# A change to a kernel

A Trainium2 kernel in raw Bass. Each change is traced through the code before it is run; then its result is given, and at the end why.

## The inputs

The reference program's inputs, by name, type and shape:

~~~text
x: float32 [3125, 256]
src: int32 [50000]
dst: int32 [50000]
edge_attr_128: float32 [50000, 128]
edge_attr_16: float32 [50000, 16]
edge_attr_64: float32 [50000, 64]
edge_weight1: float32 [50000, 1]
L0_gnn_W_in2f: float32 [256, 256]
L0_gnn_Wf1: float32 [64, 256]
L0_gnn_bf1: float32 [256]
L0_gnn_Wf2: float32 [256, 256]
L0_gnn_bf2: float32 [256]
L0_gnn_Wo1: float32 [256, 256]
L0_gnn_bo1: float32 [256]
L0_gnn_Wo2: float32 [256, 256]
L0_gnn_bo2: float32 [256]
L0_ffn_router_w: float32 [8, 256]
L0_ffn_w1: float32 [8, 256, 256]
L0_ffn_b1: float32 [8, 256]
L0_ffn_w2: float32 [8, 256, 256]
L0_ffn_b2: float32 [8, 256]
L1_gnn_W_l: float32 [256, 256]
L1_gnn_b_l: float32 [256]
L1_gnn_W_r: float32 [256, 256]
L1_gnn_b_r: float32 [256]
L1_gnn_W_e: float32 [16, 256]
L1_gnn_att: float32 [4, 64]
L1_gnn_W_res: float32 [256, 256]
L1_gnn_bias: float32 [256]
L1_ffn_Wg: float32 [256, 8]
L1_ffn_bg: float32 [8]
L1_ffn_W1: float32 [8, 256, 1024]
L1_ffn_b1: float32 [8, 1024]
L1_ffn_W2: float32 [8, 1024, 256]
L1_ffn_b2: float32 [8, 256]
L2_gnn_W1: float32 [256, 128]
L2_gnn_b1: float32 [128]
L2_gnn_W2: float32 [128, 64]
L2_gnn_b2: float32 [64]
L2_gnn_W3: float32 [64, 128]
L2_gnn_b3: float32 [128]
L2_gnn_W4: float32 [128, 256]
L2_gnn_b4: float32 [256]
L2_ffn_Wr: float32 [256, 8]
L2_ffn_br: float32 [8]
L2_ffn_W1: float32 [8, 256, 256]
L2_ffn_b1: float32 [8, 256]
L2_ffn_g1: float32 [8, 256]
L2_ffn_be1: float32 [8, 256]
L2_ffn_m1: float32 [8, 256]
L2_ffn_v1: float32 [8, 256]
L2_ffn_W2: float32 [8, 256, 256]
L2_ffn_b2: float32 [8, 256]
L2_ffn_g2: float32 [8, 256]
L2_ffn_be2: float32 [8, 256]
L2_ffn_m2: float32 [8, 256]
L2_ffn_v2: float32 [8, 256]
L2_ffn_Wo: float32 [8, 256, 256]
L2_ffn_bo: float32 [8, 256]
L3_gnn_Wn: float32 [256, 256]
L3_gnn_bn: float32 [256]
L3_gnn_We: float32 [256, 128]
L3_gnn_be: float32 [256]
L3_gnn_attn: float32 [1, 1, 256]
L3_ffn_gate_w: float32 [256, 8]
L3_ffn_gate_b: float32 [8]
L3_ffn_w1: float32 [8, 256, 1024]
L3_ffn_b1: float32 [8, 1024]
L3_ffn_w2: float32 [8, 1024, 256]
L3_ffn_b2: float32 [8, 256]
~~~

## The kernel

This version passes the check below. Parts that the changes do not touch are left out, as marked.

~~~python
from contextlib import ExitStack
import numpy as np
import concourse.bass as bass
from concourse import mybir
F32 = mybir.dt.float32
I32 = mybir.dt.int32
BF16 = mybir.dt.bfloat16
FP16 = mybir.dt.float16
U16 = mybir.dt.uint16
ALU = mybir.AluOpType
ACT = mybir.ActivationFunctionType
AX = mybir.AxisListType
P = 128
N = 3125
D = 256
DC = D // P
E = 50000
NT = -(-N // P)
NP = NT * P
TAIL = N - (NT - 1) * P
EC = E // P
EX = E - EC * P
PAIR = 2 * P
BATCH = 4
# ... lines 25 to 29 left out
PAIRS = NB * TWO
# ... lines 31 to 36 left out
SPAN = 512
SPANS = -(-NP // SPAN)
CELLS = NT * SPANS
KEYS = CELLS + 1
ITEMS = PAIRS + NT * (SPANS - 1)
# ... lines 42 to 44 left out
def at(tensor, t, width):
    if isinstance(t, int):
        return tensor[:, t * width:(t + 1) * width]
    return tensor[:, bass.ds(t * width, width)]
class Placement:
    def __init__(self, nc, s, key, other, fields, weighted):
        self.key, self.other, self.fields, self.weighted = key, other, fields, weighted
        self.first = {}
        at_column = 0
        for name, width in fields:
# ... lines 55 to 57 left out
        self.width = at_column + META
        self.pos = self.meta = None
        self.blanked = None
        self.records = nc.dram_tensor(f"records_by_{key}", [SLOTS, self.width], F32, kind="Internal").ap()
# ... lines 62 to 64 left out
    def __init__(self, eng, sem, base=0):
        self.eng, self.sem, self.base, self.n = eng, sem, base, 0
# ... lines 67 to 80 left out
    def sb(self, name, shape, dt=F32):
        return self.ctx.enter_context(self.nc.sbuf_tensor(f"{self.name}_{name}", shape, dt))
    def ps(self, name, shape, dtype=F32):
        return self.ctx.enter_context(self.nc.psum_tensor(f"{self.name}_{name}", shape, dtype))
    def sem(self, name):
        self.sems.append(self.nc.alloc_semaphore(f"{self.name}_{name}"))
        return self.sems[-1]
# ... lines 88 to 93 left out
        self.ident = s.sb("ident", [P, P])
        self.before = s.sb("before", [P, P])
        self.ones = s.sb("ones", [P, P])
        self.zeros = s.sb("zeros", [P, 512])
        self.eps = s.sb("eps", [P, 1])
        self.columns = s.sb("columns", [P, P])
        self.rank8 = s.sb("rank8", [P, NT * EXPERTS])
        self.mean16 = s.sb("mean16", [P, NT * 16])
        self.dinv = s.sb("dinv", [P, NT])
# ... lines 103 to 111 left out
        self.counts = nc.dram_tensor("counts", [(ITEMS + P) * P, SPAN], U16, kind="Internal").ap()
# ... lines 113 to 117 left out
        if width not in self.tables:
            self.tables[width] = self.nc.dram_tensor(f"table{width}", [NP, width], F32, kind="Internal").ap()
        return self.tables[width]
def row(vector):
    return vector.rearrange("(o n) -> o n", o=1)
def column(vector):
    return vector.rearrange("(p o) -> p o", o=1)
def spread(vector):
    return row(vector).to_broadcast([P, vector.shape[0]])
# ... lines 127 to 142 left out
        self.ps = s.ps("turn", [P, 2, 512])
# ... lines 144 to 184 left out
    def turn(self, pe, net, q, k, width=D, tick=None):
# ... lines 186 to 189 left out
        for lo in range(0, width, P):
# ... lines 191 to 193 left out
    def keep(self, act, q, k, rows=P, chunks=DC):
# ... lines 195 to 199 left out
    def project(self, pe, q, k, out, weights, last=True):
# ... lines 201 to 208 left out
        index = s.sb("index", [P, P], I32)
# ... lines 210 to 256 left out
        wide, one = [P, EC + 1], [P, NT]
# ... lines 258 to 266 left out
        t["ps"] = s.ps("ps_sums", [P, 2, 512])
# ... lines 268 to 300 left out
        base, pairs, first = t["base"], t["pairs"], t["first"]
# ... lines 302 to 329 left out
        for lo, hi, p in ((0, EC, P), (EC, EC + 1, EX)):
# ... lines 331 to 345 left out
class CellNumbering:
    COLUMNS = 13
    GROUPS = EC // COLUMNS
    PARTS = 5
    ROWS = EC // PARTS
    OF_PART = ROWS // COLUMNS
    def __init__(self, s, net, shared, to, near, far, weight):
        self.to, self.near, self.far, self.weight, self.t = to, near, far, weight, shared
        assert self.COLUMNS * self.GROUPS == EC and self.OF_PART * self.COLUMNS == self.ROWS <= P and self.OF_PART % 2 == 0
        wide, cells, blocks = [P, EC + 1], [P, CELLS], [P, NT]
# ... lines 356 to 361 left out
        self.before = s.sb("cell_before", [P, P], BF16)
        self.ident = s.sb("cell_ident", [P, P], BF16)
        self.nothing = s.sb("cell_nothing", [P, KEYS], BF16)
# ... lines 365 to 380 left out
        self.ones = s.sb("cell_ones", cells)
# ... lines 382 to 386 left out
        self.first = s.sb("cell_first", blocks)
        self.end = s.sb("cell_end", blocks)
        self.ps = s.ps("cell_ps", [P, 2, 512])
# ... lines 390 to 404 left out
        bank = self.ps if c < 4 else self.t["ps"]
        lo = c % 2 * 256
# ... lines 407 to 426 left out
        for lo, hi, p in ((0, EC, P), (EC, EC + 1, EX)):
# ... lines 428 to 445 left out
        for lo, hi, p in ((0, EC, P), (EC, EC + 1, EX)):
# ... lines 447 to 454 left out
        link(dve.tensor_copy(self.count[:, :], t["ps"][:, 1, 0:CELLS]))
# ... lines 456 to 519 left out
    def tensor(self, pe, net):
# ... lines 521 to 544 left out
        for c in range(self.PARTS + 1):
            rows = self.ROWS if c < self.PARTS else P
# ... lines 547 to 555 left out
        with pe.Fori(0, self.PARTS) as i:
            with pe.Fori(0, self.OF_PART // turns) as u:
                for n in range(turns):
# ... lines 559 to 561 left out
                    for c in range(self.COLUMNS):
                        j = m * self.COLUMNS + c
                        out = self.ps[:, (n * self.COLUMNS + c) % 2, 0:CELLS]
                        own = self.ident[0:self.ROWS, bass.ds(j, 1)].to_broadcast([self.ROWS, P])
# ... lines 566 to 570 left out
class Scatter:
    def __init__(self, s, net, to, columns, ring, chunks, first=0, last=True, placed=None):
        self.to, self.a, self.columns, self.ring, self.chunks = to, net.a, columns, ring, chunks
# ... lines 574 to 578 left out
        self.loaded = [s.sem(f"loaded_{to.key}{b}") for b in range(ring)]
# ... lines 580 to 587 left out
    def load(self, sp, q, i, b):
# ... lines 589 to 591 left out
        for name, w in self.to.fields:
            c = self.to.first[name]
            rows = self.a[name][0:EC * P, :].rearrange("(p j) w -> p (j w)", p=P)
# ... lines 595 to 610 left out
    def load_left(self, sp):
        for b in range(self.ring):
            sp.wait_ge(self.scattered[b], self.chunks // self.ring * 16 * self.columns)
        for n, (j, w_j, p) in enumerate(self.left):
            rec = tiled(self.rec[n][0:p, 0:w_j * self.to.width], self.to.width)
            for name, w in self.to.fields:
                c = self.to.first[name]
                if j < EC:
                    rows = tiled(self.a[name][0:EC * P, :].rearrange("(p j) w -> p (j w)", p=P)[:, j * w:(j + w_j) * w], w)
                else:
                    rows = self.a[name][EC * P:E, :].unsqueeze(1)
# ... lines 622 to 648 left out
def batch_records(records, q, lo, hi):
    rows = records[bass.ds(q * (BATCH * P), BATCH * P), :]
# ... lines 651 to 671 left out
        ps = s.ps("ps", [P, 2, 512])
# ... lines 673 to 761 left out
def mark_nodes(eng, net, onehot, near):
    wide = [P, BATCH, P]
    return eng.tensor_tensor(tiled(onehot[:, :], P), net.columns[:, :].unsqueeze(1).to_broadcast(wide),
                             near.unsqueeze(2).to_broadcast(wide), ALU.is_equal)
class Gather:
    def __init__(self, s, net, placed, table, width, lo):
        self.net, self.placed, self.table, self.width, self.lo, self.n = net, placed, table, width, lo, placed.width - lo
        self.rec = [s.sb(f"rec{b}", [P, BATCH * self.n]) for b in range(RING)]
        self.idx = [s.sb(f"idx{b}", [P, BATCH], I32) for b in range(RING)]
        self.rows = [s.sb(f"rows{b}", [P, BATCH * width]) for b in range(RING)]
# ... lines 772 to 784 left out
    def load(self, sp, more=None):
# ... lines 786 to 801 left out
    def column(self, b, c, k=None):
        c -= self.lo
        if k is None:
            return tiled(self.rec[b][:, :], self.n)[:, :, c]
        return self.rec[b][:, k * self.n + c:k * self.n + c + 1]
# ... lines 807 to 809 left out
    def hot(self, eng, q, i, b, tick=None):
# ... lines 811 to 845 left out
    width = ps.shape[1]
    for lo in range(0, width, 512):
        n = min(512, width - lo)
        ins = pe.matmul(ps[:, lo:lo + n], net.zeros[:, 0:P], net.zeros[:, 0:n], start=opens, stop=not opens)
    return ins
BESIDE = EC // NB * NB
def l0_gnn_edges(net):
    nc, a = net.nc, net.a
    HC = D // P
    WIDE = BATCH * P
# ... lines 856 to 875 left out
        loaded = s.sem("loaded")
# ... lines 877 to 1049 left out
        loaded = s.sem("loaded")
# ... lines 1051 to 1140 left out
GROUP = UN * P
# ... lines 1142 to 1151 left out
        moe_front(net, name, logits, router, xT=xT)
# ... lines 1153 to 1155 left out
def moe_front(net, name, logits, router, keeps_tokens=False, xT=None, xn=None):
    nc, a = net.nc, net.a
    by_expert = router.shape[0] == EXPERTS
    with ExitStack() as ctx:
        s = net.scope(name + "f", ctx)
        f = Front(s)
        rows = s.sb("rows", [EXPERTS, D])
        w = s.sb("w", [P, DC * EXPERTS])
        ps = s.ps("ps", [P, 3, 512])
# ... lines 1165 to 1168 left out
        kept = s.sem("kept")
# ... lines 1170 to 1273 left out
            one = s.sb("one", [P, NT * EXPERTS])
            two = s.sb("two", [P, NT * EXPERTS])
# ... lines 1276 to 1281 left out
            ps = s.ps("ps", [P, 2, 512])
            loaded = s.sem("loaded")
# ... lines 1284 to 1421 left out
def moe_bias(net, name, mix, bias, acc):
    nc = net.nc
    with ExitStack() as ctx:
        s = net.scope(name + "b", ctx)
        rows = s.sb("rows", [EXPERTS, D])
        own = [s.sb(f"own{b}", [P, EXPERTS]) for b in range(UN)]
        ownT = [s.sb(f"ownT{b}", [EXPERTS, P]) for b in range(UN)]
        ps_t = s.ps("ps_t", [EXPERTS, 3, 512])
        ps = s.ps("ps", [P, 3, 512])
        loaded = s.sem("loaded")
        taken = s.sem("taken")
        turned = s.sem("turned")
        kept = s.sem("kept")
# ... lines 1435 to 1476 left out
def moe_experts(net, name, xT, mix, acc, layers, last):
# ... lines 1478 to 1483 left out
    with ExitStack() as ctx:
# ... lines 1485 to 1487 left out
        hT = [s.sb(f"hT{l}", [P, widths[l + 1] * GROUP]) for l in range(len(layers))]
# ... lines 1489 to 1492 left out
        own = [[s.sb(f"own{l}_{v}", [P, widths[l + 1]]) for v in range(min(2, len(vs)))]
# ... lines 1494 to 1573 left out
        def _(act):
# ... lines 1575 to 1580 left out
            with act.Fori(0, EXPERTS // 2) as i:
                for b in range(2):
# ... lines 1583 to 1590 left out
                    with act.Fori(0, NI) as g:
                        q = e * NI + g
                        for l, (_, vs, func) in enumerate(layers):
# ... lines 1594 to 1596 left out
                            for c in range(halves[l]):
                                half, m = divmod(c, widths[l + 1])
                                act.wait_ge(products, q * H + starts[l] + c + 1)
                                act.activation(hT[l][:, m * GROUP + half * PART:m * GROUP + (half + 1) * PART],
                                               ps_h[:, c % 4, 0:PART], func,
                                               bias=own[l][0][:, m:m + 1],
                                               scale=own[l][1][:, m:m + 1] if len(vs) > 1 else 1.0)\
                                    .then_inc(active, 1)
        @block.vector
        def _(dve):
# ... lines 1607 to 1617 left out
            for l, (_, vs, _) in enumerate(layers):
                if len(vs) > 1:
                    bias, gain, shift, mean, var = (t[:, :] for t in vec[l])
# ... lines 1621 to 1635 left out
SLICE = 2 * P
class Counting:
    EACH = 12
    HOTS = 3
    HALF = PAIRS // 2
    def __init__(self, s, net, groups):
        self.net, self.placed, self.groups = net, net.by_src, groups
# ... lines 1643 to 1654 left out
        self.ones = s.sb("ones_bf16", [P, P], BF16)
# ... lines 1656 to 1684 left out
    def prepare_sync(self, sp):
        for h in range(2):
            rows = self.placed.records[h * self.HALF * PAIR:(h + 1) * self.HALF * PAIR, :].rearrange("(t s) r -> t s r", s=PAIR)
            sp.dma_start(self.meta[:, h * PAIR * 2:(h + 1) * PAIR * 2].rearrange("t (s r) -> t s r", r=2),
                         rows[:, :, self.placed.far:self.placed.near + 1]).then_inc(self.meta_loaded, 16)
    def prepare_pool(self, pool):
        pool.iota(self.item_i[:, :], pattern=[[1, self.run]], base=0, channel_multiplier=0).then_inc(self.iotas, 1)
        pool.iota(self.pair_i[:, :], pattern=[[self.HALF, 2]], base=0, channel_multiplier=1).then_inc(self.iotas, 1)
        pool.iota(self.row_i[:, :], pattern=[[1, SPAN]], base=0, channel_multiplier=0).then_inc(self.iotas, 1)
    def prepare_tensor(self, pe, ps):
# ... lines 1695 to 1700 left out
        pe.matmul(ps[:, 6, 0:self.run], self.ones[0:NT, :], at(self.begun, 0, self.run), start=True, stop=True).then_inc(self.counted, 1)
# ... lines 1702 to 1786 left out
    def store(self, act, g, b, u):
        n = g * self.EACH + u
        act.wait_ge(self.total_ready, n + 2)
        act.dma_start(self.net.counts[bass.ds(n * P, P), :], self.total[b * self.EACH + u][:, :]).then_inc(self.total_stored[b], 16)
# ... lines 1791 to 1802 left out
def moe_sparse(net, name, router, bias, kind, choices, groups, w1, b1, func, w2, b2, keeps_tokens=False, counts=False):
# ... lines 1804 to 1808 left out
        moe_front(net, name, logits, router, keeps_tokens, xn=xn)
# ... lines 1810 to 1814 left out
def moe_scatter(net, name, xn, to, counting):
    nc = net.nc
    with ExitStack() as ctx:
# ... lines 1818 to 1820 left out
            ps = s.ps("ps", [P, 7, 512])
# ... lines 1822 to 1833 left out
        def _(pool):
# ... lines 1835 to 1838 left out
            for t in range(NT):
                rows = P if t < NT - 1 else TAIL
# ... lines 1841 to 1845 left out
def moe_groups(net, name, to, w1, b1, func, w2, b2, counting):
    nc, a = net.nc, net.a
    F = a[w1].shape[2]
    FC = F // P
    BANKS = FC // 2
    TILES = SLICE // P
    with ExitStack() as ctx:
# ... lines 1853 to 1855 left out
        rows = [s.sb(f"rows{b}", [P, TILES * D]) for b in range(2)]
        xT = [s.sb(f"xT{b}", [P, DC * SLICE]) for b in range(2)]
        hT = [s.sb(f"hT{b}", [P, FC * SLICE]) for b in range(2)]
# ... lines 1859 to 1867 left out
        loaded = s.sem("loaded")
# ... lines 1869 to 1892 left out
        def _(sp):
            sp.dma_start(b1_rows[:, :], a[b1].rearrange("e (c p) -> (e c) p", p=P)).then_inc(loaded, 16)
            sp.dma_start(b2_all[:, :], spread(a[b2].rearrange("e d -> (e d)"))).then_inc(loaded, 16)
            def load_in(g, i, b):
                e = expert_of(sp, g)
                sp.wait_ge(turned, g + 1)
                sp.dma_start(tiled(rows[b][:, :], D),
                             to.tokens[bass.ds(g * SLICE, SLICE), :].rearrange("(t p) d -> p t d", p=P)).then_inc(rows_loaded[b], 16)
# ... lines 1901 to 1955 left out
        def _(act):
# ... lines 1957 to 1961 left out
            def activate(g, i, b):
                e = expert_of(act, g)
                act.wait_ge(outs, (g + 1) * TILES)
                for n in range(BANKS):
                    act.wait_ge(hidden, (g + 2) * BANKS + n + 1)
                    act.sem_inc(act_tick, 1)
                    for m in (2 * n, 2 * n + 1):
                        ins = act.activation(at(hT[b], m, SLICE), ps_h[:, n, (m % 2) * SLICE:(m % 2 + 1) * SLICE], func,
                                             bias=b1_cols[:, bass.ds(e * FC + m, 1)])
# ... lines 1971 to 2028 left out
def moe_combine(net, name, to):
    nc = net.nc
    LARGEST = float(np.finfo(np.float32).max)
    with ExitStack() as ctx:
        s = net.scope(name + "o", ctx)
        rows = [s.sb(f"rows{c}", [P, NT * D]) for c in range(to.choices)]
# ... lines 2035 to 2040 left out
        def _(pool):
            for t in range(NT):
                for c in range(to.choices):
                    pool.indirect_dma_start(at(rows[c], t, D), None, to.outputs,
                                            bass.IndirectOffsetOnAxis(to.slot_out[c][:, t:t + 1], 0)).then_inc(gathered[t // UN], 16)
# ... lines 2046 to 2092 left out
def edge_means(net):
    nc = net.nc
    placed = net.by_dst
    lo = placed.first["edge_attr_16"]
    W = 17
    firsts = [sum(1 for a, _ in ATTR_PRODUCTS if a < n) for n in range(4)]
    with ExitStack() as ctx:
# ... lines 2100 to 2103 left out
        ident = s.sb("ident_bf16", [P, P], BF16)
# ... lines 2105 to 2109 left out
        ps = s.ps("ps", [P, NT * W])
        ps_t = s.ps("ps_t", [P, RING, 1024], BF16)
        ident_ready = s.sem("ident_ready")
        loaded = [s.sem(f"loaded{b}") for b in range(RING)]
# ... lines 2114 to 2119 left out
        kept = s.sem("kept")
# ... lines 2121 to 2134 left out
        def _(sp):
# ... lines 2136 to 2139 left out
            def keep(q, i, b):
                sp.wait_ge(kept, RING + q + 1)
                sp.dma_start(net.attr_parts[bass.ds(q * P, P), :], partsT[b][:, :]).then_inc(stored[b], 16)
# ... lines 2143 to 2146 left out
        def _(pe):
# ... lines 2148 to 2150 left out
            def add(q, i, b):
# ... lines 2152 to 2157 left out
                pe.wait_ge(kept, q + 1)
# ... lines 2159 to 2165 left out
        def _(act):
            act.sem_inc(kept, RING)
            def first(q, i, b):
                act.wait_ge(loaded[b], i * 16 + 16)
                act.wait_ge(turned, q + 1)
                act.activation(copies(parts[b], 0), repeated(tiled(rec[b][:, :], n)[:, :, 0:16], 0), ACT.Copy).then_inc(first_ready, 1)
            def second(q, i, b):
                act.wait_ge(rest_ready, q + 1)
                act.activation(copies(parts[b], 1), repeated(tiled(rest[b][:, :], 16), 1), ACT.Copy).then_inc(second_ready, 1)
            def keep(q, i, b):
# ... lines 2176 to 2179 left out
                act.activation(partsT[b][:, :], ps_t[:, b, 0:BATCH * P], ACT.Copy).then_inc(kept, 1)
# ... lines 2181 to 2184 left out
        def _(dve):
            link = Chain(dve, chain)
            dve.tensor_copy(ident[:, :], net.ident[:, :]).then_inc(ident_ready, 1)
# ... lines 2188 to 2201 left out
            sums = tiled(ps[:, :], W)
# ... lines 2203 to 2210 left out
def gat_edges(net, name, heads, each, table, lo, logits_of, tops=None):
    nc = net.nc
    KH = BATCH * heads
    W = heads * (each + 1)
# ... lines 2215 to 2217 left out
    with ExitStack() as ctx:
# ... lines 2219 to 2268 left out
        def _(dve):
# ... lines 2270 to 2317 left out
            def add(k):
                def step(q, i, b):
# ... lines 2320 to 2325 left out
                    for h in range(heads):
                        own = slice(h * (each + 1), (h + 1) * (each + 1))
# ... lines 2328 to 2336 left out
        def _(pe):
# ... lines 2338 to 2369 left out
            def spread(q, i, b):
                pe.wait_ge(shrink_ready, q * TWO + TWO)
                for m in range(BATCH):
                    ins = pe.matmul(at(ps_top, m, heads), at(nodehot[b], m, P), top_at(b, m // 2), start=True, stop=True)
                    if m == 0 and (not isinstance(q, int) or q):
                        ins.then_inc(g.hot_free, 1)
                ins.then_inc(spread_top, 1)
# ... lines 2377 to 2380 left out
        def _(act):
# ... lines 2382 to 2387 left out
            def turn(q, i, b):
                act.wait_ge(hot_turned, q + 1)
                act.activation(outside[b][:, :], ps_hot[:, :], ACT.Copy, bias=-HUGE, scale=HUGE)
                act.activation(nodehot[b][:, :], ps_hot[:, :], ACT.Copy).then_inc(nodehot_ready, 1)
# ... lines 2392 to 2394 left out
            def weigh(q, i, b):
# ... lines 2396 to 2399 left out
                for k in range(TWO):
                    act.wait_ge(summed, q * TWO + k + 1)
                    for m in (2 * k, 2 * k + 1):
                        out = by_head(at(weighted, m, W), each + 1)
                        for h in range(heads):
                            lo = m * g.width + h * each
                            act.activation(out[:, h, 0:each], g.rows[b][:, lo:lo + each], ACT.Copy,
                                           scale=power[b][:, m * heads + h:m * heads + h + 1])
                        ins = act.activation(out[:, :, each], at(power[b], m, heads), ACT.Copy)
# ... lines 2409 to 2411 left out
            def flush(q, i, b):
                for k in range(TWO):
# ... lines 2414 to 2418 left out
                    if tops is not None:
                        act.activation(at(tops, blk, heads), top_at(b, k), ACT.Copy).then_inc(flushed, 1)
                    act.activation(at(net.work, blk, W), total[k][:, :], ACT.Copy).then_inc(flushed, 1)
            skewed(act, (3, shrinks), (3, weigh), (0, turn), (4, flush))
class L1Logits:
    SLOPE = 0.2
    def __init__(self, net, xr, att, s, g, ps_x, nodehot, logit, logit_ready, nodehot_ready):
        self.net, self.xr, self.att, self.g = net, xr, att, g
# ... lines 2427 to 2432 left out
        self.loaded = s.sem("we_loaded")
# ... lines 2434 to 2436 left out
        self.sums = s.sem("e_sums")
        self.x_read = s.sem("x_read")
        self.bent = s.sem("bent")
# ... lines 2440 to 2447 left out
    def load_batch(self, sp, q, b):
        sp.dma_start(self.attrT[b][:, :], self.net.attr_parts[bass.ds(q * P, P), :]).then_inc(self.attr_loaded[b], 16)
# ... lines 2450 to 2470 left out
    def tensor(self, pe, q, i, b):
# ... lines 2472 to 2474 left out
        for k in range(TWO):
# ... lines 2476 to 2481 left out
            ins.then_inc(self.sums, 1)
    def vector_steps(self):
        return self.vector_early, self.vector_middle, self.vector_late, self.hot
    def join(self, dve, q, b, k):
        dve.wait_ge(self.sums, q * TWO + k + 1)
        dve.tensor_tensor(self.e[k][:, :], self.ps_x[:, k, 0:2 * D], at(self.g.rows[b], k, 2 * D), ALU.add).then_inc(self.x_read, 1)
    def bend(self, dve, q, k):
        e = self.e[k][:, :]
        dve.wait_ge(self.x_read, q * TWO + TWO + k + 1)
        dve.scalar_tensor_tensor(e, e, self.SLOPE, e, ALU.mult, ALU.max).then_inc(self.bent, 1)
# ... lines 2492 to 2499 left out
    def multiply(self, pool, q):
        for k in range(TWO):
            e = tiled(self.e[k][:, :], D)
            pool.wait_ge(self.bent, q * TWO + k + 1)
# ... lines 2504 to 2525 left out
def l1_nodes(net, xr, res, att, own_logit):
    nc, a = net.nc, net.a
    H, C = 4, 64
    W = H * (C + 1)
    table = net.table(D)
    with ExitStack() as ctx:
# ... lines 2532 to 2534 left out
        bs = {n: s.sb(n, [P, D]) for n in ("b_l", "b_r", "bias")}
# ... lines 2536 to 2540 left out
        ps = s.ps("ps", [P, 3, 2 * 512])
        loaded = s.sem("loaded")
# ... lines 2543 to 2551 left out
        def _(sp):
            for n, w in ws.items():
                sp.dma_start(w[:, :].rearrange("p (c n) -> p c n", c=DC), chunked(a[f"L1_gnn_{n}"])).then_inc(loaded, 16)
            for n, v in bs.items():
                sp.dma_start(v[:, :], spread(a[f"L1_gnn_{n}"])).then_inc(loaded, 16)
            sp.dma_start(att[:, :], spread(a["L1_gnn_att"].rearrange("h c -> (h c)"))).then_inc(loaded, 16)
# ... lines 2558 to 2563 left out
        def _(dve):
# ... lines 2565 to 2575 left out
            def residual(t, i, k):
                dve.tensor_tensor(at(res, t, D), ps[:, THIRD[k], 512:512 + D], bs["bias"][:, :], ALU.add)
# ... lines 2578 to 2596 left out
        def _(pe):
            f.start_tensor(pe)
            pe.wait_ge(loaded, 128)
            def turn(t, i, k):
# ... lines 2601 to 2603 left out
                pe.transpose(f.ps[0:16, k % 2, D:D + P], mean[k][:, :], net.ident[:, :])
                f.turn(pe, net, t, k)
            def project(t, i, k):
                pe.wait_ge(f.xT_ready, UN + t + 1)
                pe.wait_ge(joined, third_free(t))
                for n, (name, w) in enumerate(ws.items()):
# ... lines 2610 to 2613 left out
        def _(act):
            f.start_scalar(act)
            f.root(act, net)
            def keep(t, i, k):
                act.wait_ge(f.turned, UN + t + 1)
                act.wait_ge(f.projected, t + 1)
                act.activation(meanT[k][:, :], f.ps[0:16, k % 2, D:D + P], ACT.Copy)
                f.keep(act, t, k)
            skewed(act, (0, keep), ring=UN, total=NT)
def l1_finish(net, res, own_logit, top):
    nc = net.nc
    H, C = 4, 64
    W = H * (C + 1)
    with ExitStack() as ctx:
# ... lines 2628 to 2654 left out
        def _(dve):
# ... lines 2656 to 2660 left out
            dve.wait_ge(weights_ready, 1)
            link(dve.tensor_tensor(total[:, :], acc[:, :, C], top[:, :], ALU.mult))
            link(dve.tensor_tensor(total[:, :], total[:, :], own_logit[:, :], ALU.add))
            link(dve.reciprocal(total[:, :], total[:, :]))
            link(dve.tensor_tensor(top[:, :], top[:, :], total[:, :], ALU.mult))
            link(dve.tensor_tensor(own_logit[:, :], own_logit[:, :], total[:, :], ALU.mult))
            heads = low[:, :].rearrange("p (n c) -> p n c", c=C)
            link(dve.tensor_tensor(heads, acc[:, :, 0:C], every(top), ALU.mult))
            link(dve.tensor_tensor(v, v, low[:, :], ALU.add))
            dve.wait_ge(xl_loaded, 16)
            link(dve.tensor_tensor(heads, xl[:, :].rearrange("p (n c) -> p n c", c=C), every(own_logit), ALU.mult))
            link(dve.tensor_tensor(v, v, low[:, :], ALU.add))
            link(dve.tensor_scalar(low[:, :], v, 0.0, None, ALU.min))
            dve.sem_inc(to_power, 1)
# ... lines 2675 to 2697 stand in the diff
        loaded = s.sem("loaded")
        diag_ready = s.sem("diag_ready")
# ... lines 2700 to 2706 stand in the diff
        span_summed = s.sem("span_summed")
        span_scaled = s.sem("span_scaled")
        bent = s.sem("bent")
        projected = s.sem("projected")
# ... lines 2711 to 2720 stand in the diff
                    for t in range(NT):
                        n = c * SPANS + g
# ... lines 2723 to 2732 stand in the diff
            else:
# ... lines 2734 to 2743 stand in the diff
                    for t in range(NT):
                        if t % 2 == 0:
                            load_counts(sp, g, t, (c * SPANS + g) * NT + t)
        @block.tensor
        def _(pe):
            for g in range(SPANS):
                for j, t in enumerate(tiles(g)):
                    pe.wait_ge(diag_ready, t + 1)
                    if g >= 4 and j == 0:
                        pe.wait_ge(row_ready, g - 3)
# ... lines 2754 to 2773 stand in the diff
                lhsT = at(hs[c % 2], t, k_in)
                if t == 0 and n >= 2:
                    pe.wait_ge(span_scaled, n - 1)
# ... lines 2777 to 2790 stand in the diff
        def _(dve):
            for t in range(NT):
# ... lines 2793 to 2808 stand in the diff
                    return
                dve.wait_ge(projected, n + 1)
                dve.wait_ge(biased, 1)
                dve.tensor_tensor(net.x[:, 4 * g * D:4 * g * D + len(tiles(g)) * D], net.x[:, 4 * g * D:4 * g * D + len(tiles(g)) * D],
# ... lines 2813 to 2822 stand in the diff
                    take(n - 1)
            def close():
                scale(len(CONVS) * SPANS - 1)
                take(len(CONVS) * SPANS - 1)
            spans_of(visit, close)
        @block.gpsimd
# ... lines 2829 to 2835 stand in the diff
                    for t in range(1, NT, 2):
                        load_counts(pool, g, t, (c * SPANS + g) * NT + t)
        @block.scalar
        def _(act):
            for g in range(SPANS):
# ... lines 2841 to 2856 stand in the diff
                if c == 3:
                    return
# ... lines 2859 to 2873 stand in the diff
                    take(n - 1)
            spans_of(visit, lambda: None)
def gcn_nodes(net, name, out, weights):
    nc, a = net.nc, net.a
    n = a[weights].shape[1]
    with ExitStack() as ctx:
        s = net.scope(name, ctx)
        f = Front(s)
        w = s.sb("w", [P, DC * n])
        ps = s.ps("ps", [P, 3, 512])
        loaded = s.sem("loaded")
        out_done = s.sem("out_done")
        pe_tick = s.sem("pe_tick")
        block = ctx.enter_context(nc.Block())
        @block.sync
        def _(sp):
            sp.dma_start(w[:, :].rearrange("p (c n) -> p c n", c=DC), chunked(a[weights])).then_inc(loaded, 16)
        @block.vector
        def _(dve):
# ... lines 2893 to 2896 left out
            def take_out(t, i, k):
                dve.wait_ge(f.projected, UN + t + 1)
                dve.tensor_scalar(at(out, t, n), ps[:, THIRD[k], 0:n], at(net.dinv, t, 1), None, ALU.mult).then_inc(out_done, 1)
# ... lines 2900 to 2919 left out
def l2_gnn(net):
    hs = [net.work[:, n * NT * P:(n + 1) * NT * P] for n in range(2)]
    gcn_nodes(net, "l2a", hs[0], "L2_gnn_W1")
    gcn_dense(net, hs)
class L3Logits:
    SLOPE = 0.01
    def __init__(self, net, wide, s, g, ps_x, nodehot, logit, logit_ready, nodehot_ready):
        self.net, self.wide, self.g, self.logit, self.logit_ready = net, wide, g, logit, logit_ready
# ... lines 2928 to 2951 left out
    def vector_middle(self, dve, q, i, b):
        self.g.wait_rows(dve, i, b)
        dve.wait_ge(self.step, 2 * q + 1)
        dve.tensor_tensor(self.edge[:, :], self.edge[:, :], tiled(self.g.rows[b][:, :], D + 1)[:, :, D], ALU.add)\
# ... lines 2956 to 2961 left out
    def vector_early(self, dve, q, i, b):
# ... lines 2963 to 2965 left out
        for k in range(BATCH):
            ins = dve.tensor_tensor_reduce(at(self.prod, k, P), self.g.columns(b, k, 0, P), self.wide[:, :], 1.0, 0.0,
                                           ALU.mult, ALU.add, self.edge[:, k:k + 1])
        ins.then_inc(self.step, 1)
def l3_gnn(net):
    with ExitStack() as ctx:
        s = net.scope("l3", ctx)
        wide = s.sb("wide", [P, P])
        l3_nodes(net, wide)
        gat_edges(net, "l3e", 1, D, net.table(D + 1), 0, lambda *args: L3Logits(net, wide, *args))
        l3_finish(net)
def l3_nodes(net, wide):
    nc, a = net.nc, net.a
    W = D + 1
    table = net.table(W)
    with ExitStack() as ctx:
# ... lines 2982 to 2997 left out
        ps = s.ps("ps", [P, 3, 512])
        loaded = s.sem("loaded")
# ... lines 3000 to 3011 left out
        def _(sp):
            sp.dma_start(wn[:, :].rearrange("p (c n) -> p c n", c=DC), chunked(a["L3_gnn_Wn"])).then_inc(loaded, 16)
            sp.dma_start(we[:, :].rearrange("p (c n) -> p c n", c=DC), chunked(a["L3_gnn_We"])).then_inc(loaded, 16)
            for c in range(DC):
                sp.dma_start(be[:, c:c + 1], column(a["L3_gnn_be"][c * P:(c + 1) * P])).then_inc(loaded, 16)
                sp.dma_start(attn_col[:, c:c + 1], column(vector[c * P:(c + 1) * P])).then_inc(loaded, 16)
            sp.dma_start(attn[:, :], spread(vector)).then_inc(loaded, 16)
            sp.dma_start(bn[:, :], spread(a["L3_gnn_bn"])).then_inc(loaded, 16)
# ... lines 3020 to 3024 left out
        def _(dve):
            link = Chain(dve, chain)
            dve.wait_ge(loaded, 128)
            for c in range(DC):
                link(dve.tensor_scalar(at(attn_cols, c, P), net.ones[:, :], attn_col[:, c:c + 1], None, ALU.mult))
# ... lines 3030 to 3033 left out
            link(dve.tensor_copy(wide[:, :], ps_w[:, 1, 0:P]))
# ... lines 3035 to 3039 left out
            def bias(t, i, k):
# ... lines 3041 to 3043 left out
            def attend(t, i, k):
                dve.wait_ge(biased, UN + t + 1)
                dve.sem_inc(dve_tick, 1)
                dve.tensor_copy(h[:, bass.ds(t * W, D)], at(held, k, D))
                dve.tensor_tensor_reduce(at(prod, k, D), at(held, k, D), attn[:, :], 1.0, 0.0,
                                         ALU.mult, ALU.add, dot[:, k:k + 1]).then_inc(dotted, 1)
            def finish(t, i, k):
                dve.wait_ge(dotted, t + 1)
                dve.tensor_scalar(h[:, bass.ds(t * W + D, 1)], dot[:, k:k + 1], const[:, :], None, ALU.add).then_inc(h_ready, 1)
            skewed(dve, (0, lambda t, i, k: f.normalize(dve, net, i, k)), (4, finish), (3, attend), (2, bias), ring=UN, total=NT)
        @block.tensor
        def _(pe):
            f.start_tensor(pe)
            pe.wait_ge(loaded, 128)
            for c in range(DC):
                for m in range(DC):
                    pe.transpose(ps_w[:, 0, c * D + m * P:c * D + (m + 1) * P],
                                 wn[:, m * D + c * P:m * D + (c + 1) * P], net.ident[:, :])
# ... lines 3062 to 3080 left out
def l3_finish(net):
    nc = net.nc
    W = D + 1
# ... lines 3084 to 3100 left out
        net = Net(nc, arrays, ctx)
# ... lines 3102 to 3117 left out
def kernel(**inputs):
# ... lines 3119 to 3122 left out
    for name, value in inputs.items():
        arrays[f"in_{name}"] = np.ascontiguousarray(value)
        aps[name] = nc.dram_tensor(f"in_{name}", value.shape, mybir.dt.from_np(arrays[f"in_{name}"].dtype),
# ... lines 3126 to 3130 left out
~~~

## The check

Each version is built for the chip and then run in the instruction-level simulator with its race detector on. The run must end, and the outputs must be finite and agree with the reference within bounds. A version can fail by a data race, a semaphore race, a deadlock, NaN or inf, wrong values, a read of memory that it has not written, or a refusal by the build. The simulator fills memory that was never written with NaN and refuses most reads of bytes that still belong to an earlier tile.

## Change 1, to the kernel above

~~~diff
--- before.py
+++ after.py
@@ -2675,23 +2675,33 @@
             link(dve.scalar_tensor_tensor(v, v, 0.0, net.x[:, :], ALU.max, ALU.add))
             dve.wait_ge(powered, 1)
             link(dve.scalar_tensor_tensor(net.x[:, :], low[:, :], -1.0, v, ALU.add, ALU.add))
-CONVS = ((128, "L2_gnn_b1", "L2_gnn_W2", 64), (64, "L2_gnn_b2", "L2_gnn_W3", 128),
-         (128, "L2_gnn_b3", None, 128), (128, None, "L2_gnn_W4", D))
+CONVS = ((128, "L2_gnn_b1", "L2_gnn_W2", 64), (64, "L2_gnn_b2", None, 64),
+         (64, None, "L2_gnn_W3", 128), (128, None, "L2_gnn_W4", D))
+KEPT = (0, 1, 6)
 def gcn_dense(net, hs):
     nc, a = net.nc, net.a
-    SLOTS_IN, WIDE = NT, 10
-    STEPS = SPANS * NT
+    WIDE = 10
+    HALF = SPAN // 2
+    passing = [g for g in range(SPANS) if g not in KEPT]
     SCALE, BEND, PROJECT, TAKE = 5, 6, 8, 11
+    def tiles(g):
+        return range(4 * g, min(4 * g + 4, NT))
+    def width(g):
+        return len(tiles(g)) * P
+    def halved(c, g):
+        return CONVS[c][0] == 64 and width(g) == SPAN
     with ExitStack() as ctx:
         s = net.scope("l2d", ctx)
-        counts = [s.sb(f"counts{b}", [P, SPAN], U16) for b in range(SLOTS_IN)]
+        counts = [s.sb(f"counts{b}", [P, SPAN], U16) for b in range(NT)]
+        kept = {g: s.sb(f"kept{g}", [P, NT * width(g)], U16) for g in KEPT}
         wide = [s.sb(f"wide{b}", [P, SPAN]) for b in range(WIDE)]
         diag = [s.sb(f"diag{b}", [P, P]) for b in range(2)]
         dinv_row = s.sb("dinv_row", [P, SPANS * SPAN])
         scaled = [s.sb(f"scaled{b}", [P, SPAN]) for b in range(2)]
         hT = [s.sb(f"hT{b}", [P, SPAN]) for b in range(2)]
-        w = {n: s.sb(n, [k, a[n].shape[1]]) for n, k in (("L2_gnn_W2", P), ("L2_gnn_W3", 64), ("L2_gnn_W4", P))}
-        bias = {n: s.sb(n, [k, 1]) for n, k in (("L2_gnn_b1", P), ("L2_gnn_b2", 64), ("L2_gnn_b3", P))}
+        w = {n: s.sb(n, [P, a[n].shape[1]]) for n in ("L2_gnn_W2", "L2_gnn_W3", "L2_gnn_W4")}
+        bias = {n: s.sb(n, [P, 1]) for n in ("L2_gnn_b1", "L2_gnn_b2")}
+        third_bias = s.sb("third_bias", [1, P])
         last_bias = s.sb("last_bias", [P, D])
         ps = s.ps("ps", [P, 2, 512])
         ps_p = s.ps("ps_p", [P, 2, 1024])
@@ -2700,7 +2710,7 @@
         diag_used = s.sem("diag_used")
         row_ready = s.sem("row_ready")
         biased = s.sem("biased")
-        counts_loaded = [s.sem(f"counts_loaded{b}") for b in range(SLOTS_IN)]
+        counts_loaded = [s.sem(f"counts_loaded{b}") for b in range(NT)]
         cast_act = s.sem("cast_act")
         cast_dve = s.sem("cast_dve")
         multiplied = s.sem("multiplied")
@@ -2711,10 +2721,6 @@
         taken = s.sem("taken")
         pe_tick = s.sem("pe_tick")
         block = ctx.enter_context(nc.Block())
-        def tiles(g):
-            return range(4 * g, min(4 * g + 4, NT))
-        def width(g):
-            return len(tiles(g)) * P
         def spans_of(visit, close):
             for c in range(len(CONVS)):
                 for g in range(SPANS):
@@ -2723,10 +2729,24 @@
                         visit(c, g, t, n, n * NT + t)
             close()
         def load_counts(eng, g, t, k):
+            c = k // NT // SPANS
+            if c and g in KEPT:
+                return
             first_row = eng.value_load(net.cell_row[0:1, t * SPANS + g:t * SPANS + g + 1], min_val=0, max_val=P * (ITEMS - 1))
-            if k >= SLOTS_IN:
-                wait_cast(eng, k - SLOTS_IN)
-            eng.dma_start(counts[t][:, 0:width(g)], net.counts[bass.ds(first_row, P), 0:width(g)]).then_inc(counts_loaded[t], 16)
+            before = loads(c, g) - 1
+            if before:
+                eng.wait_ge(counts_loaded[t], 16 * before)
+            order = passing.index(g) + c * len(passing) if g in passing else 0
+            if order:
+                c_last, g_last = divmod(order - 1, len(passing))
+                wait_cast(eng, (c_last * SPANS + passing[g_last]) * NT + t)
+            eng.dma_start(taken_in(g, t), net.counts[bass.ds(first_row, P), 0:width(g)]).then_inc(counts_loaded[t], 16)
+        def taken_in(g, t):
+            return at(kept[g], t, width(g)) if g in KEPT else counts[t][:, 0:width(g)]
+        def loads(c, g):
+            if c == 0:
+                return g + 1
+            return SPANS + (c - 1) * len(passing) + (sum(1 for n in passing if n <= g) if g in passing else 0)
         def wait_cast(eng, k):
             if k % 2 == 0:
                 eng.wait_ge(cast_act, k // 2 + 1)
@@ -2734,10 +2754,11 @@
                 eng.wait_ge(cast_dve, k // 2 + 1)
         @block.sync
         def _(sp):
-            for n, t in list(w.items()):
-                sp.dma_start(t[:, :], a[n]).then_inc(loaded, 16)
-            for n, t in list(bias.items()):
-                sp.dma_start(t[:, :], column(a[n])).then_inc(loaded, 16)
+            for n, t in list(w.items()) + list(bias.items()):
+                rows = a[n] if n in w else column(a[n])
+                for lo in range(0, P, rows.shape[0]):
+                    sp.dma_start(t[lo:lo + rows.shape[0], :], rows).then_inc(loaded, 16)
+            sp.dma_start(third_bias[:, :], row(a["L2_gnn_b3"])).then_inc(loaded, 16)
             sp.dma_start(last_bias[:, :], spread(a["L2_gnn_b4"])).then_inc(loaded, 16)
             for c in range(len(CONVS)):
                 for g in range(SPANS):
@@ -2754,20 +2775,27 @@
                     ins = pe.matmul(ps_p[:, g % 4 // 2, g % 2 * 512 + j * P:g % 2 * 512 + (j + 1) * P], net.ones[:, :], diag[t % 2][:, :],
                                     start=True, stop=True)
                     ins.then_inc(diag_used, 1)
-            pe.wait_ge(loaded, 112)
+            pe.wait_ge(loaded, 144)
             pe.wait_ge(row_ready, SPANS)
             def project(n):
                 c, g = divmod(n, SPANS)
                 k_in, _, weights, n_out = CONVS[c]
-                pe.wait_ge(bent, n + 1) if c < 3 else pe.wait_ge(span_scaled, n + 1)
+                pe.wait_ge(bent, n + 1) if c < 2 else pe.wait_ge(span_scaled, n + 1)
                 if n >= 2:
                     pe.wait_ge(taken, n - 1)
+                sums = hT[n % 2] if c < 2 else scaled[n % 2]
                 for j, t in enumerate(tiles(g)):
                     out = ps_p[:, n % 2, j * n_out:(j + 1) * n_out]
+                    own = slice(0, k_in)
+                    if halved(c, g):
+                        own = slice(j // 2 * k_in, (j // 2 + 1) * k_in)
+                        j %= 2
                     if weights is None:
-                        ins = pe.transpose(out, at(hT[n % 2], j, P), net.ident[:, :])
-                    else:
-                        ins = pe.matmul(out, at(hT[n % 2] if c < 3 else scaled[n % 2], j, P)[0:k_in, :], w[weights][:, :], start=True, stop=True)
+                        ins = pe.transpose(out, sums[own, j * P:(j + 1) * P], net.ident[own, own])
+                        continue
+                    if c == 2:
+                        pe.matmul(out, net.ones[0:1, :], third_bias[:, :], start=True, stop=False)
+                    ins = pe.matmul(out, sums[own, j * P:(j + 1) * P], w[weights][own, :], start=c != 2, stop=True)
                 ins.then_inc(projected, 1)
             def multiply(c, g, t, n, k):
                 k_in = CONVS[c][0]
@@ -2777,14 +2805,21 @@
                 if g == 0 and c and t % 4 == 0:
                     pe.wait_ge(taken, (c - 1) * SPANS + t // 4 + 1)
                 wait_cast(pe, k)
-                pe.matmul(ps[0:k_in, n % 2, 0:width(g)], lhsT, wide[k % WIDE][:, 0:width(g)], start=t == 0, stop=False)\
-                    .then_inc(multiplied, 1)
+                if halved(c, g):
+                    pe.matmul(ps[0:k_in, n % 2, 0:HALF], lhsT, wide[k % WIDE][:, 0:HALF], start=t == 0, stop=False)
+                    ins = pe.matmul(ps[k_in:P, n % 2, 0:HALF], lhsT, wide[k % WIDE][:, HALF:SPAN], start=t == 0, stop=False)
+                else:
+                    ins = pe.matmul(ps[0:k_in, n % 2, 0:width(g)], lhsT, wide[k % WIDE][:, 0:width(g)], start=t == 0, stop=False)
+                ins.then_inc(multiplied, 1)
                 if t == PROJECT and n:
                     project(n - 1)
                 if t == NT - 1:
                     for j, own in enumerate(tiles(g)):
-                        ins = pe.matmul(ps[0:k_in, n % 2, j * P:(j + 1) * P], at(hs[c % 2], own, k_in), net.ident[:, :],
-                                        start=False, stop=own == tiles(g)[-1])
+                        lo = 0
+                        if halved(c, g):
+                            lo, j = j // 2 * k_in, j % 2
+                        ins = pe.matmul(ps[lo:lo + k_in, n % 2, j * P:(j + 1) * P], at(hs[c % 2], own, k_in), net.ident[:, :],
+                                        start=False, stop=own == tiles(g)[-1] or halved(c, g) and j == 1)
                     ins.then_inc(span_summed, 1)
             spans_of(multiply, lambda: project(len(CONVS) * SPANS - 1))
         @block.vector
@@ -2793,16 +2828,20 @@
                 if t >= 2:
                     dve.wait_ge(diag_used, t - 1)
                 dve.tensor_scalar(diag[t % 2][:, :], net.ident[:, :], at(net.dinv, t, 1), None, ALU.mult).then_inc(diag_ready, 1)
-            dve.wait_ge(loaded, 112)
+            dve.wait_ge(loaded, 144)
             def scale(n):
                 c, g = divmod(n, SPANS)
                 k_in = CONVS[c][0]
                 dve.wait_ge(span_summed, n + 1)
                 if n >= 2:
                     dve.wait_ge(projected, n - 1)
-                    dve.wait_ge(bent, min(n - 1, 3 * SPANS))
-                dve.tensor_tensor(scaled[n % 2][0:k_in, 0:width(g)], ps[0:k_in, n % 2, 0:width(g)],
-                                  dinv_row[0:k_in, g * SPAN:g * SPAN + width(g)], ALU.mult).then_inc(span_scaled, 1)
+                    dve.wait_ge(bent, min(n - 1, 2 * SPANS))
+                cols = HALF if halved(c, g) else width(g)
+                for h in range(2 if halved(c, g) else 1):
+                    own, first = slice(h * k_in, (h + 1) * k_in), g * SPAN + h * HALF
+                    ins = dve.tensor_tensor(scaled[n % 2][own, 0:cols], ps[own, n % 2, 0:cols],
+                                            dinv_row[own, first:first + cols], ALU.mult)
+                ins.then_inc(span_scaled, 1)
             def take(n):
                 c, g = divmod(n, SPANS)
                 if c < 3:
@@ -2813,10 +2852,10 @@
                                   ps_p[:, n % 2, 0:len(tiles(g)) * D], ALU.add).then_inc(taken, 1)
             def visit(c, g, t, n, k):
                 if k % 2:
-                    dve.wait_ge(counts_loaded[t], 16 * (n + 1))
+                    dve.wait_ge(counts_loaded[t], 16 * loads(c, g))
                     if k >= WIDE:
                         dve.wait_ge(multiplied, k - WIDE + 1)
-                    dve.tensor_copy(wide[k % WIDE][:, 0:width(g)], counts[t][:, 0:width(g)]).then_inc(cast_dve, 1)
+                    dve.tensor_copy(wide[k % WIDE][:, 0:width(g)], taken_in(g, t)).then_inc(cast_dve, 1)
                 if t == SCALE and n:
                     scale(n - 1)
                 if t == TAKE and n:
@@ -2829,7 +2868,7 @@
         def _(pool):
             for c in range(len(CONVS)):
                 if c == 1:
-                    pool.wait_ge(loaded, 112)
+                    pool.wait_ge(loaded, 144)
                     pool.tensor_tensor(tiled(net.x[:, :], D), tiled(net.x[:, :], D),
                                        last_bias[:, :].unsqueeze(1).to_broadcast([P, NT, D]), ALU.add).then_inc(biased, 1)
                 for g in range(SPANS):
@@ -2841,16 +2880,17 @@
                 act.wait_ge(diag_used, tiles(g)[-1] + 1)
                 act.activation(dinv_row[:, g * SPAN:g * SPAN + width(g)], ps_p[:, g % 4 // 2, g % 2 * 512:g % 2 * 512 + width(g)], ACT.Copy)\
                     .then_inc(row_ready, 1)
-            act.wait_ge(loaded, 112)
+            act.wait_ge(loaded, 144)
             def bend(n):
                 c, g = divmod(n, SPANS)
-                if c == 3:
+                if c > 1:
                     return
                 k_in, b = CONVS[c][0], CONVS[c][1]
                 act.wait_ge(span_scaled, n + 1)
                 if n >= 2:
                     act.wait_ge(projected, n - 1)
-                act.activation(hT[n % 2][0:k_in, 0:width(g)], scaled[n % 2][0:k_in, 0:width(g)], ACT.Relu, bias=bias[b][:, :])\
+                rows, cols = (2 * k_in, HALF) if halved(c, g) else (k_in, width(g))
+                act.activation(hT[n % 2][0:rows, 0:cols], scaled[n % 2][0:rows, 0:cols], ACT.Relu, bias=bias[b][0:rows, :])\
                     .then_inc(bent, 1)
             def take(n):
                 c, g = divmod(n, SPANS)
@@ -2859,15 +2899,15 @@
                 n_out = CONVS[c][3]
                 act.wait_ge(projected, n + 1)
                 for j, t in enumerate(tiles(g)):
-                    ins = act.activation(at(hs[(c + 1) % 2], t, n_out), ps_p[:, n % 2, j * n_out:(j + 1) * n_out], ACT.Copy,
-                                         scale=at(net.dinv, t, 1))
+                    ins = act.activation(at(hs[(c + 1) % 2], t, n_out), ps_p[:, n % 2, j * n_out:(j + 1) * n_out],
+                                         ACT.Copy if c < 2 else ACT.Relu, scale=at(net.dinv, t, 1))
                 ins.then_inc(taken, 1)
             def visit(c, g, t, n, k):
                 if k % 2 == 0:
-                    act.wait_ge(counts_loaded[t], 16 * (n + 1))
+                    act.wait_ge(counts_loaded[t], 16 * loads(c, g))
                     if k >= WIDE:
                         act.wait_ge(multiplied, k - WIDE + 1)
-                    act.activation(wide[k % WIDE][:, 0:width(g)], counts[t][:, 0:width(g)], ACT.Copy).then_inc(cast_act, 1)
+                    act.activation(wide[k % WIDE][:, 0:width(g)], taken_in(g, t), ACT.Copy).then_inc(cast_act, 1)
                 if t == BEND and n:
                     bend(n - 1)
                 if t == TAKE and n:
~~~

### Trace

1. Hunks in order, with NT=25, SPANS=7, width(6)=128, passing=[2,3,4,5].
- `CONVS` reordered, `KEPT` added, `halved` true for c=1,2 with g<6.
- New SBUF `kept[g]`, `third_bias`; `w` and `bias` now have 128 rows.
- `counts_loaded` stays 25 semaphores; `tiles` and `width` move up.
- `load_counts`: skips kept spans, new waits, `taken_in`, `loads`.
- Sync loads duplicate 64-row tensors; `loaded` 112 becomes 144.
- `project`: `own` slices, a bias matmul for c=2, into `ps_p` bank 2·(n%2).
- `multiply` and the self-loop matmuls write partition halves of `ps`.
- DVE `scale` in halves, `bent` cap 14; casts use `loads` and `taken_in`.
- Pool wait 144; ACT `bend` stops at c>1, `take` uses Relu for c=2.

2. `loaded`. W2 has 128 rows (1 DMA), W3 64 (2), W4 128 (1), b1 128 (1), b2 64 (2), `third_bias` 1, `last_bias` 1. Nine DMAs give 144, the full count, so every waiter sees all of them. All 128 rows of each `w` and `bias` tile are written.

3. `counts_loaded[t]`. c=0 issues 7 loads, giving 16…112. `loads(1,2)`=8, `loads(1,5)`=11, `loads(2,2)`=12, `loads(3,5)`=7+8+4=19. Kept spans: `loads(1,0)`=7, `loads(1,6)`=7, `loads(2,0)`=11; these values are already passed. Can two DMAs in flight fill one count? `eng.wait_ge(counts_loaded[t], 16 * before)` holds each load until all earlier ones on that semaphore are complete. Each t has one issuer, by parity.

4. Could the consumer's wait for 16·(g+1) be crossed by a later load? At c=0 the g=1 load follows g=0's completion, so 16 is reached only by g=0's full count. Later increments are ordered after the issuer's own wait at that value.

5. Reuse of `counts[t]`. (0,2): order 0, first use. (0,3): order 1, waits the cast of (0,2,t), k=50+t. (1,2): order 4, divmod(3,4)=(0,3), passing[3]=5, waits (0,5,t). (3,5): order 15, divmod(14,4)=(3,2), waits (3,4,t). Each is the previous reader. Every k still casts, so `k // 2 + 1` holds. `c = k // NT // SPANS` recovers c. All waits point to smaller k, so no cycle forms.

6. Space per partition. `kept`: 25·512·2·2 + 25·128·2 = 57600 bytes. With `counts` 25600, `wide` 20480, `dinv_row` 14336, `scaled` and `hT` 8192, `diag` 1024 and weights about 3300, the scope holds about 130.5 KB. `net.x` adds 25600 and `work` at least 26000 (25·260·4). Printed constants add about 6.5 KB plus `rank8`. That is about 189 KB against about 208 KiB usable. The other persistent tensors are left out, so the total cannot be formed. Keeping exactly spans 0, 1 and 6 is a tight fit.

7. Halved `multiply`. Two matmuls with `start=t == 0` write partitions 0:64 and 64:128 of one bank, columns 0:256. The Trainium skill, "PSUM — Partial Sum Buffer", states that a first matmul clears bits only in the quadrants it writes, so the groups are independent. Both operands span rows 0:128, so these are column tiles. Self loops: j=0,1 give lo=0 and j=2,3 give lo=64, with columns (j%2)·128. `stop` is set on original j=1 and j=3. That matches the column-to-node mapping. For g=6, only [0:64, 0:128] is written and read.

8. `scale`. h=1 reads `ps[64:128]` and `dinv_row[64:128, g·512+256:…]`. `dinv_row` came from `ones` times `diag`, so it fills all partitions. Start partitions agree, and only one input is in SBUF. `span_scaled` rides on the second op of an in-order queue. For c≥2, `scaled[n%2]` is read by PE; `wait_ge(projected, n - 1)` covers that. `bent` totals 14, and the cap min(n−1,14) is reachable.

9. `bend`. Halved: rows 128, columns 256, with the duplicated b2. For c=1, g=6: rows 64, columns 128, the region `scale` wrote. `project` waits `bent` ≥ n+1 for n≤13, reachable.

10. Arithmetic. Layer 3 now aggregates 64-wide h2 first, then applies W3, which is linear and equivalent. `take` for c=1 stores dinv·h2. For c=2, PSUM holds b3 + S·W3, and `take` gives Relu(dinv·x) = dinv·Relu(x) since dinv is positive. The bias matmul clears the bank's bits, writes its columns, and the next matmul adds there. Finished columns of earlier j keep their data. `hs` layouts follow `n_out` 64, 64, 128 and `k_in` 64, 64, 128. The values agree.

11. Row tiles in `project`, c=1, n=7 (g=0). `out` is `ps_p[:, 1, j·64:(j+1)·64]`, computed before `j %= 2`, so columns 0:256 lie in one bank on all 128 partitions. j=0,1 transpose `sums[0:64]` with `ident[0:64,0:64]`. j=2,3 use `sums[64:128]` with `ident[64:128,64:128]`. These occupy row groups 0–63 and 64–127, which are different row tiles. Is anything between j=1 and j=2? The loop has no `wait_ge`, and the only increment is `ins.then_inc(projected, 1)` after the loop. The Trainium skill, "PSUM — Partial Sum Buffer", states that different row tiles may not access one bank at the same time, that software must synchronise them, and that two such writes of one tiling mode to one bank and quadrant raise the collision error. Its "TensorE: Matmul & The Clock Gate" page states that matmuls in distinct row groups run concurrently. Program order therefore does not separate them.

12. c=2 repeats the pattern in columns 0:512 of one bank. For j=2 the bias matmul with `ones[0:1]` sits in row tile 0. The next matmul reads rows 64:128 and accumulates onto the same bytes, with no wait between them. The old c=1 projection used rows 0:64 only, so the mixing of row tiles is new.

13. Weighing. Semaphore counts, buffer reuse, written regions and arithmetic all close. The SBUF total stays unformed, and a refusal for space is possible but not shown. The fault that the printed lines show is unsynchronised TensorE writes from different row tiles into one `ps_p` bank. It is first met at `project(7)`, on every schedule, and again throughout c=2. The forecast is a PSUM bank conflict reported as a data race.

Verdict before the run: it fails with a data race (chance of passing: 35 in 100).

### Result

The version failed with a data race.

~~~text
PsumBankConflict: PSUM bank conflict (core 0): PE WRITE(l2d_ps_p) and the earlier PE WRITE(l2d_ps_p) both use PSUM bank 4, partitions 0-31, and nothing orders them: the earlier instruction is PE instruction #11929 and engine PE is only synchronized with PE instructions through #11909. PSUM collision: two Tensor Engine matmuls from different row tiles (stationary operands at SBUF partitions 0 and 64, tiling mode 64x128) write the same PSUM bank quadrant (partitions 0-127 and 0-127) without ordering. The PE array runs different row tiles of one tiling mode concurrently; on trn2 this is NRT error 1004 (PSUM_COLLISION) at 4 or more fp32 columns per matmul and silently wrong sums at 1-2 columns.
Prior Instruction I-22238 :  PE Matmult out=[dt.float32@l2d_ps_p_set+1088:[[2048, 128], [1, 64]]] in=[dt.float32@net_ident_set:[[128, 64], [1, 64]], dt.float32@l2d_hT1_set+128:[[512, 64], [1, 128]]] start_tensor_calc=True stop_tensor_calc=True is_transpose=True tile_size=(64, 128) tile_position=(0, 0) 
Current Instruction I-22239 :  PE Matmult out=[dt.float32@l2d_ps_p_set+1152:[[2048, 128], [1, 64]]] in=[dt.float32@net_ident_set+8256:[[128, 64], [1, 64]], dt.float32@l2d_hT1_set+32768:[[512, 64], [1, 128]]] start_tensor_calc=True stop_tensor_calc=True is_transpose=True tile_size=(64, 128) tile_position=(64, 0) 
~~~

## Trying a fix

Steps 11 and 12 found this. I-22238 and I-22239 are j=1 and j=2 of `project` for n=7: `l2d_hT1` from partitions 0 and 64, both into PSUM bank 4 of `ps_p`. Each row tile gets its own bank, and the c=2 bias moves to its tile's rows.

~~~diff
--- before.py
+++ after.py
@@ -2691,4 +2691,7 @@
     def halved(c, g):
         return CONVS[c][0] == 64 and width(g) == SPAN
+    def out_column(c, g, j):
+        n_out = CONVS[c][3]
+        return j // 2 * 512 + j % 2 * n_out if halved(c, g) else j * n_out
     with ExitStack() as ctx:
         s = net.scope("l2d", ctx)
@@ -2702,5 +2705,5 @@
         w = {n: s.sb(n, [P, a[n].shape[1]]) for n in ("L2_gnn_W2", "L2_gnn_W3", "L2_gnn_W4")}
         bias = {n: s.sb(n, [P, 1]) for n in ("L2_gnn_b1", "L2_gnn_b2")}
-        third_bias = s.sb("third_bias", [1, P])
+        third_bias = s.sb("third_bias", [P, P])
         last_bias = s.sb("last_bias", [P, D])
         ps = s.ps("ps", [P, 2, 512])
@@ -2759,5 +2762,5 @@
                 for lo in range(0, P, rows.shape[0]):
                     sp.dma_start(t[lo:lo + rows.shape[0], :], rows).then_inc(loaded, 16)
-            sp.dma_start(third_bias[:, :], row(a["L2_gnn_b3"])).then_inc(loaded, 16)
+            sp.dma_start(third_bias[:, :], spread(a["L2_gnn_b3"])).then_inc(loaded, 16)
             sp.dma_start(last_bias[:, :], spread(a["L2_gnn_b4"])).then_inc(loaded, 16)
             for c in range(len(CONVS)):
@@ -2786,5 +2789,6 @@
                 sums = hT[n % 2] if c < 2 else scaled[n % 2]
                 for j, t in enumerate(tiles(g)):
-                    out = ps_p[:, n % 2, j * n_out:(j + 1) * n_out]
+                    lo = out_column(c, g, j)
+                    out = ps_p[:, n % 2, lo:lo + n_out]
                     own = slice(0, k_in)
                     if halved(c, g):
@@ -2795,5 +2799,6 @@
                         continue
                     if c == 2:
-                        pe.matmul(out, net.ones[0:1, :], third_bias[:, :], start=True, stop=False)
+                        pe.matmul(out, net.ident[own, own.start:own.start + 1].to_broadcast([k_in, P]), third_bias[own, :],
+                                  start=True, stop=False)
                     ins = pe.matmul(out, sums[own, j * P:(j + 1) * P], w[weights][own, :], start=c != 2, stop=True)
                 ins.then_inc(projected, 1)
@@ -2900,5 +2905,6 @@
                 act.wait_ge(projected, n + 1)
                 for j, t in enumerate(tiles(g)):
-                    ins = act.activation(at(hs[(c + 1) % 2], t, n_out), ps_p[:, n % 2, j * n_out:(j + 1) * n_out],
+                    lo = out_column(c, g, j)
+                    ins = act.activation(at(hs[(c + 1) % 2], t, n_out), ps_p[:, n % 2, lo:lo + n_out],
                                          ACT.Copy if c < 2 else ACT.Relu, scale=at(net.dinv, t, 1))
                 ins.then_inc(taken, 1)
~~~

Column 512 of `ps_p[:, n % 2]` starts a second bank, so rows 0 to 63 and 64 to 127 never share one within a projection, and `taken` separates reuse. The bias matmul now selects one copy of b3 through a one-hot column of `ident`, on the same rows as the product. No SBUF is added and nine loads still give 144. The risks are the broadcast fp32 stationary operand and a later fault that the collision hid. Chance of passing: 84 in 100.

The patched version passed the check.

The run confirms that the cause is gone and that the broadcast stationary operand is accepted; the patched version was not run on a chip. The patch cures the fault: `out_column` changes the banks written and adds no wait. No part of the change is given up; the bias matmul spans 64 rows instead of one. No run tested that bias hunk alone. "`project` for n=7" is an inference: `l2d_hT1` also fits n=9 and n=11, and n=7 is the first.

## Why change 1 failed

Different row tiles of one tiling mode run concurrently and must not write one PSUM bank quadrant without ordering. The rule comes from the message and from the Trainium skill, "PSUM — Partial Sum Buffer".

Before the change, the projection matmuls sliced their operand with `[0:k_in, :]` and the transposes took all 128 rows, so every projection operand started at row 0 and two row tiles never met in a bank.

A chip would be harmed: 64 columns is above the 4 at which error 1004 is raised.

The trace in hindsight. The forecast was right. Step 11 decided it.

Step 6 miscounts: "Printed constants add about 6.5 KB". They add 5800 bytes (1536+2048+4+512+1600+100) plus 800 for `rank8`, so the partial total, with weights and biases at 3336, is 188768 bytes. That step also rested on left-out lines for the size of `net.x` and for the lower bound on `work`, and its remark on a tight fit was a guess. The passing run of the patched version settles the space doubt: the build accepted the kernel.

Step 12's conflict at c=2 was never run to a failure; the patched version moves those outputs to separate banks too. Step 13's "throughout c=2" overstates it: span g=6 (n=20) is not halved, and its projection operands all start at row 0. The message limits its rule to one tiling mode, and the one-row bias matmul's mode is not printed.

To carry over. When a change puts the operands of neighbouring matmuls or transposes in different row tiles, such as starts at partitions 0 and 64, compute the PSUM bank and quadrants of each output. Where two row tiles of one tiling mode write the same bank and quadrant, give each its own bank or put a semaphore wait between them, since TensorE program order does not separate them.
